# Group norm and two multi-head self-attention layers on a 48×48 grid

A Trainium2 kernel in raw Bass, and a series of changes to it. Each change is traced through the code, then its result is given.

The kernel runs group norm, a chunked query/key/value projection, attention, a second projection with position embedding, a second attention and an output projection, passing tensors between the projection and attention stages through DRAM scratch. Attention goes through 48 blocks of 384 queries, each with 12 slots (two heads, six key chunks of 384). For a slot the tensor engine writes scores into three of six PSUM banks, the vector engine keeps a running maximum and the scalar engine copies the scores to `prob`. GpSimd reduces the maximum over partitions into `mx`, vector and GpSimd subtract it, the scalar engine takes the exponential, and the tensor engine accumulates values in bank 6 and the denominator in bank 7. Each engine runs its own software-pipelined stream, and counting semaphores order the streams.

## The inputs

The reference program's inputs, by name, type and shape:

~~~text
x: float32 [2, 512, 48, 48]
L0_conv_gn_w: float32 [512]
L0_conv_gn_b: float32 [512]
L0_conv_qkv_w: float32 [1536, 512]
L0_conv_qkv_b: float32 [1536]
L0_conv_proj_w: float32 [512, 512]
L0_conv_proj_b: float32 [512]
L1_conv_Wq: float32 [576, 512]
L1_conv_Wk: float32 [576, 512]
L1_conv_Wv: float32 [512, 512]
L1_conv_Wout: float32 [512, 512]
L1_conv_bout: float32 [512]
~~~

## The kernel

This version passes the check below.

~~~python
from contextlib import ExitStack
import concourse.bass as bass
from concourse import mybir
F32 = mybir.dt.float32
F32R = mybir.dt.float32r
ALU = mybir.AluOpType
ACT = mybir.ActivationFunctionType
AX = mybir.AxisListType
P = 128
B, C, HW = 2, 512, 48 * 48
T = B * HW
CT = C // P
D = 64
PAIRS = C // (2 * D)
GROUP = C // 32
CH = 384
NCH = T // CH
TT = CH // P
KT = HW // P
JB = HW // CH
KC = KT // 3
SLOTS = 2 * KC
NB = B * PAIRS * JB
SCALE = float(D) ** -0.5
GN_EPS = 1e-5
SHIFT_DVE = 208
EXP_LAG = 8
PV_LAG = SLOTS + 5
PV_TILES = [list(range(3 * v // 2, 3 * (v + 1) // 2)) for v in range(SLOTS)]
DEN_AT = SLOTS - KT // 2
LAST_USE = [max(max(v for v in range(SLOTS) if set(PV_TILES[v]) & {3 * c, 3 * c + 1, 3 * c + 2}),
                DEN_AT + (3 * c + 2) // 2) for c in range(KC)]
def sb_(ctx, nc, name, shape, dt=F32):
    return ctx.enter_context(nc.sbuf_tensor(name, shape, dt))
def group_norm_stage(nc, x_sb, par, gmat, x_d):
    with ExitStack() as ctx:
        st = sb_(ctx, nc, "gn_stats", [P, B * CT, JB, 6])
        mv = sb_(ctx, nc, "gn_mv", [P, B * CT, 2])
        dif = sb_(ctx, nc, "gn_dif", [P, B * CT])
        vv = sb_(ctx, nc, "gn_var", [P, B * CT])
        sd = sb_(ctx, nc, "gn_sd", [P, B * CT])
        rs = sb_(ctx, nc, "gn_rstd", [P, B * CT])
        tmp = sb_(ctx, nc, "gn_tmp", [P, B * CT])
        aa = sb_(ctx, nc, "gn_scale", [P, B * CT])
        bb = sb_(ctx, nc, "gn_shift", [P, B * CT])
        pm = ctx.enter_context(nc.psum_tensor("gn_mean", [P, 512], F32))
        pv = ctx.enter_context(nc.psum_tensor("gn_pvar", [P, 512], F32))
        x_in = [ctx.enter_context(nc.semaphore(f"x_in{n}")) for n in range(B * CT)]
        stats = ctx.enter_context(nc.semaphore("stats"))
        mean_mm = ctx.enter_context(nc.semaphore("mean_mm"))
        var_mm = ctx.enter_context(nc.semaphore("var_mm"))
        dev_done = ctx.enter_context(nc.semaphore("dev_done"))
        var_done = ctx.enter_context(nc.semaphore("var_done"))
        root_done = ctx.enter_context(nc.semaphore("root_done"))
        step = ctx.enter_context(nc.semaphore("gn_step"))
        block = ctx.enter_context(nc.Block())
        N = B * CT
        @block.sync
        def _(sp):
            for n in range(N):
                b, c = divmod(n, CT)
                sp.dma_start(x_sb[:, c, b * HW:(b + 1) * HW],
                             x_d[c * P:(c + 1) * P, b * HW:(b + 1) * HW]).then_inc(x_in[n], 16)
        @block.tensor
        def _(pe):
            pe.wait_ge(stats, N)
            nc.tensor.matmul(pm[:, 0:N], gmat[:, :], mv[:, :, 0], start=True, stop=True).then_inc(mean_mm, 1)
            pe.wait_ge(dev_done, 1)
            nc.tensor.matmul(pv[:, 0:N], gmat[:, :], vv[:, :], start=True, stop=True).then_inc(var_mm, 1)
        @block.scalar
        def _(act):
            act.wait_ge(var_done, 1)
            nc.scalar.activation(sd[:, :], vv[:, :], ACT.Sqrt).then_inc(root_done, 1)
        @block.vector
        def _(dve):
            done = [0]
            def then(ins):
                done[0] += 1
                ins.then_inc(step, 1)
                return done[0]
            for n in range(N):
                b, c = divmod(n, CT)
                dve.wait_ge(x_in[n], 16)
                for j in range(JB):
                    k = then(nc.vector.bn_stats(st[:, n, j, :], x_sb[:, c, b * HW + j * CH:b * HW + (j + 1) * CH]))
            dve.wait_ge(step, k)
            for n in range(N):
                nc.vector.bn_aggr(mv[:, n, :], st[:, n, :, :]).then_inc(stats, 1)
            dve.wait_ge(stats, N)
            dve.wait_ge(mean_mm, 1)
            k = then(nc.vector.tensor_tensor(dif[:, :], mv[:, :, 0], pm[:, 0:N], ALU.subtract))
            dve.wait_ge(step, k)
            k = then(nc.vector.tensor_tensor(tmp[:, :], dif[:, :], dif[:, :], ALU.mult))
            dve.wait_ge(step, k)
            nc.vector.tensor_tensor(vv[:, :], tmp[:, :], mv[:, :, 1], ALU.add).then_inc(dev_done, 1)
            dve.wait_ge(var_mm, 1)
            nc.vector.tensor_scalar(vv[:, :], pv[:, 0:N], GN_EPS, None, ALU.add).then_inc(var_done, 1)
            dve.wait_ge(root_done, 1)
            k = then(nc.vector.reciprocal(rs[:, :], sd[:, :]))
            dve.wait_ge(step, k)
            k = then(nc.vector.tensor_tensor(tmp[:, :], rs[:, :], rs[:, :], ALU.mult))
            dve.wait_ge(step, k)
            dve.wait_ge(var_done, 1)
            k = then(nc.vector.tensor_tensor(tmp[:, :], tmp[:, :], vv[:, :], ALU.mult))
            dve.wait_ge(step, k)
            k = then(nc.vector.tensor_scalar(tmp[:, :], tmp[:, :], -0.5, 1.5, ALU.mult, ALU.add))
            dve.wait_ge(step, k)
            k = then(nc.vector.tensor_tensor(rs[:, :], rs[:, :], tmp[:, :], ALU.mult))
            dve.wait_ge(step, k)
            for b in range(B):
                s = slice(b * CT, (b + 1) * CT)
                k = then(nc.vector.tensor_tensor(aa[:, s], rs[:, s], par["gn_w"], ALU.mult))
            dve.wait_ge(step, k)
            k = then(nc.vector.tensor_tensor(tmp[:, :], aa[:, :], pm[:, 0:N], ALU.mult))
            dve.wait_ge(step, k)
            for b in range(B):
                s = slice(b * CT, (b + 1) * CT)
                k = then(nc.vector.tensor_tensor(bb[:, s], par["gn_b"], tmp[:, s], ALU.subtract))
            dve.wait_ge(step, k)
            for n in range(N):
                b, c = divmod(n, CT)
                xs = x_sb[:, c, b * HW:(b + 1) * HW]
                nc.vector.tensor_scalar(xs, xs, aa[:, n:n + 1], bb[:, n:n + 1], ALU.mult, ALU.add)
def load_stage(nc, loads):
    with ExitStack() as ctx:
        loaded = ctx.enter_context(nc.semaphore("const_loaded"))
        block = ctx.enter_context(nc.Block())
        @block.sync
        def _(sp):
            for dst, src in loads:
                sp.dma_start(dst, src).then_inc(loaded, 16)
            sp.wait_ge(loaded, 16 * len(loads))
def chunk_stage(nc, name, psum, bufs, src=None, out_proj=None, qkv=None):
    with ExitStack() as ctx:
        def sem(n):
            return ctx.enter_context(nc.semaphore(f"{name}_{n}"))
        xc, att, res, hl, vo = bufs["xc"], bufs["att"], bufs["res"], bufs["hl"], bufs["vo"]
        att_in = [sem(f"att_in{p}") for p in range(2)]
        res_in = [sem(f"res_in{p}") for p in range(2)]
        xc_ready = sem("xc_ready")
        out_mm = sem("out_mm")
        qk_mm = sem("qk_mm")
        v_mm = sem("v_mm")
        high_done = sem("high_done")
        low_done = sem("low_done")
        v_done = sem("v_done")
        q_stored, k_stored = sem("q_stored"), sem("k_stored")
        v_stored = [sem(f"v_stored{p}") for p in range(2)]
        x_stored = [sem(f"x_stored{p}") for p in range(2)]
        block = ctx.enter_context(nc.Block())
        MT = 2 * CT
        XR = CT if out_proj else 1
        def qk_bank(m):
            return psum[:, m % 4, 0:CH]
        def v_bank(p, tt):
            return psum[:, 4 + (TT * p + tt) % 2, 0:C]
        def out_bank(m):
            return psum[:, 6 + m % 2, 0:CH]
        @block.sync
        def _(sp):
            with sp.Fori(0, NCH // 2) as it:
                for p in range(2):
                    i = 2 * it + p
                    tok = bass.ds(i * CH, CH)
                    if out_proj:
                        sp.wait_ge(out_mm, CT * (2 * it))
                        sp.dma_start(att[p][:, :, :], out_proj["att"].rearrange("(c p) t -> p c t", p=P)[:, :, tok])\
                            .then_inc(att_in[p], 16)
                        sp.wait_ge(xc_ready, XR * (2 * it))
                        sp.dma_start(res[p][:, :, :], out_proj["res"].rearrange("(c p) t -> p c t", p=P)[:, :, tok])\
                            .then_inc(res_in[p], 16)
                for p in range(2):
                    i = 2 * it + p
                    tok = bass.ds(i * CH, CH)
                    if out_proj:
                        sp.wait_ge(xc_ready, XR * (i + 1))
                        sp.dma_start(out_proj["dst"].rearrange("(c p) t -> p c t", p=P)[:, :, tok], xc[p][:, :, :])\
                            .then_inc(x_stored[p], 16)
                    if qkv:
                        for half, stored in ((0, q_stored), (1, k_stored)):
                            sp.wait_ge(low_done, MT * i + CT * (half + 1))
                            sp.dma_start(
                                qkv["qk"].rearrange("m w p t -> p (m w) t")[:, half * MT:(half + 1) * MT, tok],
                                hl[half].rearrange("p m w t -> p (m w) t")).then_inc(stored, 16)
                        sp.wait_ge(v_done, TT * (i + 1))
                        sp.dma_start(qkv["v"][bass.ds(i * CH, CH), :].rearrange("(a p) d -> p a d", p=P),
                                     vo[p][:, :, :]).then_inc(v_stored[p], 16)
            for p in range(2):
                if out_proj:
                    sp.wait_ge(x_stored[p], 16 * (NCH // 2))
                if qkv:
                    sp.wait_ge(v_stored[p], 16 * (NCH // 2))
            if qkv:
                sp.wait_ge(q_stored, 16 * NCH)
                sp.wait_ge(k_stored, 16 * NCH)
        @block.tensor
        def _(pe):
            with pe.Fori(0, NCH // 2) as it:
                for p in range(2):
                    i = 2 * it + p
                    if out_proj:
                        pe.wait_ge(att_in[p], 16 * (it + 1))
                        for m in range(CT):
                            if m >= 2:
                                pe.wait_ge(xc_ready, XR * i + m - 1)
                            for c in range(CT):
                                mm = nc.tensor.matmul(out_bank(m), out_proj["w"][:, c, m * P:(m + 1) * P],
                                                      att[p][:, c, :], start=(c == 0), stop=(c == CT - 1))
                            mm.then_inc(out_mm, 1)
                    pe.wait_ge(xc_ready, XR * (i + 1))
                    if not qkv:
                        continue
                    for m in range(MT):
                        if m >= 4:
                            pe.wait_ge(low_done, MT * i + m - 3)
                        elif m == 0:
                            pe.wait_ge(low_done, MT * i)
                        for c in range(CT):
                            mm = nc.tensor.matmul(qk_bank(m), qkv["w"][:, c, m * P:(m + 1) * P], xc[p][:, c, :],
                                                  start=(c == 0), stop=(c == CT - 1 and not qkv["emb"]))
                        if qkv["emb"]:
                            e = qkv["emb"]
                            mm = nc.tensor.matmul(qk_bank(m), e["w"][:, m * P:(m + 1) * P],
                                                  e["x"][:, bass.ds(i * CH, CH)], start=False, stop=True)
                        mm.then_inc(qk_mm, 1)
                    for tt in range(TT):
                        if tt >= 2:
                            pe.wait_ge(v_done, TT * i + tt - 1)
                        elif tt == 0:
                            pe.wait_ge(v_done, TT * i)
                        for c in range(CT):
                            mm = nc.tensor.matmul(v_bank(p, tt), xc[p][:, c, tt * P:(tt + 1) * P], qkv["wv"][:, c, :],
                                                  start=(c == 0), stop=(c == CT - 1))
                        mm.then_inc(v_mm, 1)
        @block.scalar
        def _(act):
            if not qkv:
                return
            with act.Fori(0, NCH // 2) as it:
                for p in range(2):
                    i = 2 * it + p
                    for m in range(MT):
                        half, mm = divmod(m, CT)
                        if mm == 0:
                            act.wait_ge((q_stored, k_stored)[half], 16 * i)
                        act.wait_ge(qk_mm, MT * i + m + 1)
                        high = hl[half][:, mm, 0, :].bitcast(F32R)
                        if qkv["bias"] is not None:
                            a = nc.scalar.activation(high, qk_bank(m), ACT.Identity, bias=qkv["bias"][:, m:m + 1])
                        else:
                            a = nc.scalar.activation(high, qk_bank(m), ACT.Copy)
                        a.then_inc(high_done, 1)
        @block.vector
        def _(dve):
            with dve.Fori(0, NCH // 2) as it:
                for p in range(2):
                    i = 2 * it + p
                    if out_proj:
                        dve.wait_ge(res_in[p], 16 * (it + 1))
                        dve.wait_ge(x_stored[p], 16 * it)
                        if qkv:
                            dve.wait_ge(v_mm, TT * (2 * it))
                        for m in range(CT):
                            dve.wait_ge(out_mm, CT * i + m + 1)
                            nc.vector.scalar_tensor_tensor(
                                out=xc[p][:, m, :], in0=out_bank(m), scalar=out_proj["bias"][:, m:m + 1],
                                in1=res[p][:, m, :], op0=ALU.add, op1=ALU.add).then_inc(xc_ready, 1)
                    else:
                        dve.wait_ge(v_mm, TT * (2 * it))
                        nc.vector.tensor_copy(xc[p][:, :, :], src[:, :, bass.ds(i * CH, CH)]).then_inc(xc_ready, 1)
                    if not qkv:
                        continue
                    for m in range(MT):
                        half, mm = divmod(m, CT)
                        dve.wait_ge(high_done, MT * i + m + 1)
                        high, low = hl[half][:, mm, 0, :], hl[half][:, mm, 1, :].bitcast(F32R)
                        if qkv["bias"] is not None:
                            d = nc.vector.scalar_tensor_tensor(out=low, in0=qk_bank(m), scalar=qkv["bias"][:, m:m + 1],
                                                               in1=high, op0=ALU.add, op1=ALU.subtract)
                        else:
                            d = nc.vector.tensor_tensor(low, qk_bank(m), high, ALU.subtract)
                        d.then_inc(low_done, 1)
                    for tt in range(TT):
                        if tt == 0:
                            dve.wait_ge(v_stored[p], 16 * it)
                        dve.wait_ge(v_mm, TT * i + tt + 1)
                        if qkv["bv"] is not None:
                            d = nc.vector.tensor_tensor(vo[p][:, tt, :], v_bank(p, tt), qkv["bv"][:, :], ALU.add)
                        else:
                            d = nc.vector.tensor_copy(vo[p][:, tt, :], v_bank(p, tt))
                        d.then_inc(v_done, 1)
def attention_stage(nc, name, psum, bufs, qk_d, v_d, att_d):
    with ExitStack() as ctx:
        def sem(n):
            return ctx.enter_context(nc.semaphore(f"{name}_{n}"))
        kst, qst, vst, prob = bufs["kst"], bufs["qst"], bufs["vst"], bufs["prob"]
        run, fold, mx = bufs["run"], bufs["fold"], bufs["mx"]
        den, pvr, rec, ob = bufs["den"], bufs["pvr"], bufs["rec"], bufs["ob"]
        ones, sel = bufs["ones"], bufs["sel"]
        q_in = [sem(f"q_in{p}") for p in range(2)]
        k_in = [sem(f"k_in{c}") for c in range(KC)]
        v_in = [sem(f"v_in{c}") for c in range(KC)]
        scored = sem("scored")
        copied = sem("copied")
        maxed = sem("maxed")
        folded = sem("folded")
        reducing = sem("reducing")
        mx_ready = sem("mx_ready")
        dve_shifted, pool_shifted = sem("dve_shifted"), sem("pool_shifted")
        exp_done = sem("exp_done")
        pv_done = sem("pv_done")
        den_copied, pv_copied = sem("den_copied"), sem("pv_copied")
        spread = sem("spread")
        inverted = sem("inverted")
        normed = sem("normed")
        stored = [sem(f"stored{p}") for p in range(2)]
        block = ctx.enter_context(nc.Block())
        def scored_count(g):
            return SLOTS + g + 1
        def pv_count(t, v):
            return 2 * SLOTS + SLOTS * t + v + 1
        def shifted_count(g):
            return SLOTS + g + 1
        def s_bank(g):
            return psum[:, 3 * (g % 2):3 * (g % 2) + 3, 0:CH]
        pv_bank = psum[:, 6, 0:CH]
        den_bank = psum[:, 7, 0:CH]
        def chunk_of(par, s):
            e, c = divmod(s, KC)
            return prob[par][:, e, 3 * c:3 * c + 3, :]
        def parity(par, s):
            return (par + s // SLOTS) % 2, s % SLOTS
        def shift_part(engine, x, e, q0, q1):
            return engine.tensor_tensor(x[:, :, q0:q1], x[:, :, q0:q1],
                                        mx[e][:, q0:q1].unsqueeze(1).broadcast_to([P, 3, q1 - q0]), ALU.subtract)
        @block.sync
        def _(sp):
            with sp.Fori(0, B) as b, sp.Fori(0, PAIRS) as hp:
                pair = b * PAIRS + hp
                for j in range(JB):
                    t = pair * JB + j
                    sp.wait_ge(scored, scored_count(SLOTS * t - SLOTS - 1))
                    for half in range(2):
                        sp.dma_start(
                            qst[j % 2][half * D:(half + 1) * D, :, :].bitcast(F32),
                            qk_d[bass.ds(hp, 1), :, :, bass.ds(b * HW + j * CH, CH)]
                            .rearrange("m w (e p) t -> p (m w e) t", e=2)).then_inc(q_in[j % 2], 16)
                    if j == 0:
                        for c in range(KC):
                            sp.wait_ge(scored, scored_count(SLOTS * (t - 1) + KC + c))
                            for w in range(2):
                                sp.dma_start(
                                    kst[w * D:(w + 1) * D, :, c * CH:(c + 1) * CH].bitcast(F32),
                                    qk_d[bass.ds(PAIRS + hp, 1), w, :, bass.ds(b * HW + c * CH, CH)]
                                    .rearrange("m (e p) t -> p (m e) t", e=2)).then_inc(k_in[c], 16)
                    if j == 1:
                        for c in range(KC):
                            sp.wait_ge(pv_done, pv_count(t - 2, LAST_USE[c]))
                            sp.dma_start(
                                vst[:, 3 * c:3 * c + 3, :],
                                v_d[bass.ds(b * HW + c * CH, CH), bass.ds(hp * P, P)]
                                .rearrange("(a p) d -> p a d", p=P)).then_inc(v_in[c], 16)
        @block.tensor
        def _(pe):
            pe.sem_inc(scored, SLOTS)
            pe.sem_inc(pv_done, 2 * SLOTS)
            def scores(t, par, s):
                bp, bs = parity(par, s)
                blk = t + s // SLOTS
                g = SLOTS * t + s
                e, c = divmod(bs, KC)
                if bs == 0:
                    pe.wait_ge(q_in[bp], 32 * (blk // 2 + 1))
                if e == 0:
                    pe.wait_ge(k_in[c], 32 * (blk // JB + 1))
                pe.wait_ge(copied, g - 1)
                for k in range(3):
                    for w in range(2):
                        mm = nc.tensor.matmul(psum[:, 3 * (s % 2) + k, 0:CH],
                                              kst[:, e, (3 * c + k) * P:(3 * c + k + 1) * P],
                                              qst[bp][:, 2 * w + e, :], start=(w == 0), stop=(w == 1))
                mm.then_inc(scored, 1)
            def spread_den(t):
                pe.wait_ge(den_copied, t + 1)
                nc.tensor.matmul(den_bank, sel[:, :], den[:, :], start=True, stop=True).then_inc(spread, 1)
            def weigh(t, par, v):
                if v == 0:
                    pe.wait_ge(pv_copied, t)
                for kt in PV_TILES[v]:
                    if kt % 3 == 0:
                        pe.wait_ge(v_in[kt // 3], 16 * (t // JB + 1))
                        pe.wait_ge(exp_done, SLOTS * t + KC + kt // 3 + 1)
                    for e in range(2):
                        mm = nc.tensor.matmul(psum[e * D:(e + 1) * D, 6, 0:CH], vst[:, kt, e * D:(e + 1) * D],
                                              prob[par][:, e, kt, :], start=(kt == 0), stop=(kt == KT - 1))
                if v >= DEN_AT:
                    j = v - DEN_AT
                    if j == 0:
                        pe.wait_ge(inverted, 3 * t)
                    for e in range(2):
                        for odd in range(2):
                            r = 64 * e + 32 * odd
                            mm = nc.tensor.matmul(psum[r:r + 32, 7, 0:CH], ones[:, :],
                                                  prob[par][:, e, 2 * j + odd, :], start=(j == 0),
                                                  stop=(j == KT // 2 - 1), tile_position=(0, r))
                mm.then_inc(pv_done, 1)
            def body(t, par, n_scores=SLOTS, first=False):
                for v in range(SLOTS):
                    if v < n_scores and v == 0:
                        scores(t, par, PV_LAG)
                    if v == 0 and not first:
                        spread_den(t - 1)
                    weigh(t, par, v)
                    if v < n_scores and v > 0:
                        scores(t, par, PV_LAG + v)
            for s in range(2):
                first_scores(pe, nc, psum, kst, qst, q_in, k_in, s, scored)
            for s in range(2, PV_LAG):
                scores(0, 0, s)
            body(0, 0, first=True)
            with pe.Fori(0, (NB - 4) // 2) as it:
                for p in range(2):
                    body(2 * it + 1 + p, 1 - p)
            for t in range(NB - 3, NB):
                body(t, t % 2, n_scores=max(0, min(SLOTS, SLOTS * (NB - t) - PV_LAG)))
            spread_den(NB - 1)
        @block.scalar
        def _(act):
            def copy(t, par, s):
                bp, bs = parity(par, s)
                blk = t + s // SLOTS
                g = SLOTS * t + s
                act.wait_ge(maxed, g + 1)
                act.wait_ge(pv_done, pv_count(blk - 2, LAST_USE[bs % KC]))
                nc.scalar.activation(chunk_of(bp, bs), s_bank(s), ACT.Copy).then_inc(copied, 1)
            def exponential(t, par, s):
                act.wait_ge(dve_shifted, shifted_count(SLOTS * t + s))
                act.wait_ge(pool_shifted, shifted_count(SLOTS * t + s))
                x = chunk_of(par, s)
                nc.scalar.activation(x, x, ACT.Exp, scale=SCALE).then_inc(exp_done, 1)
            def evacuate(t):
                act.wait_ge(pv_done, pv_count(t, SLOTS - 1))
                act.wait_ge(spread, t)
                nc.scalar.activation(den[:, :], den_bank, ACT.Copy).then_inc(den_copied, 1)
                act.wait_ge(normed, t)
                nc.scalar.activation(pvr[:, :], pv_bank, ACT.Copy).then_inc(pv_copied, 1)
            def store(t, par):
                pair = t // JB
                pair_row, j_off = (pair % PAIRS) * P, (pair // PAIRS) * HW + (t % JB) * CH
                act.wait_ge(normed, t + 1)
                act.dma_start(att_d[bass.ds(pair_row, P), bass.ds(j_off, CH)], ob[par][:, :])\
                    .then_inc(stored[par], 16)
            def body(t, par, n_copies=SLOTS, first=False):
                for k in range(SLOTS):
                    if k == PV_LAG - 1 - EXP_LAG and not first:
                        evacuate(t - 1)
                    if k < n_copies:
                        copy(t, par, EXP_LAG + k)
                    exponential(t, par, k)
                if not first:
                    store(t - 1, 1 - par)
            for s in range(EXP_LAG):
                copy(0, 0, s)
            body(0, 0, first=True)
            with act.Fori(0, (NB - 2) // 2) as it:
                for p in range(2):
                    body(2 * it + 1 + p, 1 - p)
            body(NB - 1, (NB - 1) % 2, n_copies=SLOTS - EXP_LAG)
            evacuate(NB - 1)
            store(NB - 1, (NB - 1) % 2)
            for p in range(2):
                act.wait_ge(stored[p], 16 * (NB // 2))
        @block.gpsimd
        def _(pool):
            pool.sem_inc(pool_shifted, SLOTS)
            with pool.Fori(0, NB // 2) as it:
                for par in range(2):
                    t = 2 * it + par
                    for e in range(2):
                        u = 2 * t + e
                        pool.wait_ge(folded, 2 * (u + 1))
                        pool.wait_ge(dve_shifted, shifted_count(KC * (u - 1) - 1))
                        pool.wait_ge(pool_shifted, shifted_count(KC * (u - 1) - 1))
                        pool.sem_inc(reducing, 1)
                        nc.gpsimd.partition_all_reduce(mx[e][:, :], fold[e][:, :], P, bass.bass_isa.ReduceOp.max)\
                            .then_inc(mx_ready, 1)
                        for c in range(KC):
                            pool.wait_ge(mx_ready, u + 1)
                            pool.wait_ge(copied, SLOTS * t + KC * e + c + 1)
                            shift_part(nc.gpsimd, chunk_of(par, KC * e + c), e, SHIFT_DVE, CH)\
                                .then_inc(pool_shifted, 1)
        @block.vector
        def _(dve):
            def maximum(t, par, s, first_units=False):
                g = SLOTS * t + s
                e, c = divmod(s % SLOTS, KC)
                u = 2 * t + s // KC
                dve.wait_ge(scored, scored_count(g))
                r = run[e]
                if c == 0:
                    if not (first_units and s < SLOTS):
                        dve.wait_ge(folded, 2 * (u - 1))
                    nc.vector.tensor_copy(r[:, :, :], s_bank(s)).then_inc(maxed, 1)
                else:
                    dve.wait_ge(maxed, g)
                    nc.vector.tensor_tensor(r[:, :, :], s_bank(s), r[:, :, :], ALU.max).then_inc(maxed, 1)
                if c == KC - 1:
                    dve.wait_ge(maxed, g + 1)
                    if not (first_units and s < SLOTS):
                        dve.wait_ge(mx_ready, u - 1)
                    nc.vector.tensor_tensor(fold[e][:, :], r[:, 0, :], r[:, 1, :], ALU.max).then_inc(folded, 1)
                    dve.wait_ge(folded, 2 * u + 1)
                    nc.vector.tensor_tensor(fold[e][:, :], fold[e][:, :], r[:, 2, :], ALU.max).then_inc(folded, 1)
            def shift(t, par, s):
                dve.wait_ge(mx_ready, 2 * t + s // KC + 1)
                dve.wait_ge(copied, SLOTS * t + s + 1)
                shift_part(nc.vector, chunk_of(par, s), s // KC, 0, SHIFT_DVE).then_inc(dve_shifted, 1)
            def invert(t, third):
                if third == 0:
                    dve.wait_ge(spread, t + 1)
                    dve.wait_ge(normed, t)
                q = slice(third * P, (third + 1) * P)
                nc.vector.reciprocal(rec[:, q], psum[:, 7, q]).then_inc(inverted, 1)
            def norm(t, par):
                dve.wait_ge(inverted, 3 * (t + 1))
                dve.wait_ge(pv_copied, t + 1)
                dve.wait_ge(stored[par], 16 * (t // 2))
                nc.vector.tensor_tensor(ob[par][:, :], pvr[:, :], rec[:, :], ALU.mult).then_inc(normed, 1)
            def body(t, par, n_max=SLOTS, first=False):
                for k in range(SLOTS):
                    if k < n_max:
                        maximum(t, par, EXP_LAG + k, first_units=first)
                    n = k - (PV_LAG - EXP_LAG)
                    if not first and 0 <= n < 3:
                        invert(t - 1, n)
                        if n == 2:
                            norm(t - 1, 1 - par)
                    shift(t, par, k)
            dve.sem_inc(dve_shifted, SLOTS)
            for s in range(EXP_LAG):
                maximum(0, 0, s, first_units=True)
            body(0, 0, first=True)
            with dve.Fori(0, (NB - 2) // 2) as it:
                for p in range(2):
                    body(2 * it + 1 + p, 1 - p)
            body(NB - 1, (NB - 1) % 2, n_max=SLOTS - EXP_LAG)
            for third in range(3):
                invert(NB - 1, third)
            norm(NB - 1, (NB - 1) % 2)
def first_scores(pe, nc, psum, kst, qst, q_in, k_in, s, scored):
    if s == 0:
        pe.wait_ge(q_in[0], 32)
    pe.wait_ge(k_in[s], 32)
    for k in range(3):
        for w in range(2):
            mm = nc.tensor.matmul(psum[:, 3 * s + k, 0:CH], kst[:, 0, (3 * s + k) * P:(3 * s + k + 1) * P],
                                  qst[0][:, 2 * w, :], start=(w == 0), stop=(w == 1))
    mm.then_inc(scored, 1)
def program(nc, x, params, qkv_w, qkv_bv, proj_w, w1, w1v, w1e, wout, emb, consts, out):
    def dram(name, shape, dt=F32):
        return nc.dram_tensor(name, shape, dt, kind="Internal").ap()
    qk_d = dram("qk_scratch", (2 * CT, 2, P, T))
    v_d = dram("v_scratch", (T, C))
    att_d = dram("att_scratch", (C, T))
    h_d = dram("h_scratch", (C, T))
    with ExitStack() as ctx:
        const_sb = sb_(ctx, nc, "const_sb", [P, 32 + P + P])
        par_sb = sb_(ctx, nc, "par_sb", [P, 2 * CT + 2 * CT + CT + CT])
        ones, sel, gmat = const_sb[:, 0:32], const_sb[:, 32:32 + P], const_sb[:, 32 + P:32 + 2 * P]
        load_stage(nc, [(const_sb[:, :], consts), (par_sb[:, :], params)])
        par = {"gn_w": par_sb[:, 0:CT], "gn_b": par_sb[:, CT:2 * CT], "qkv_b": par_sb[:, 2 * CT:4 * CT],
               "proj_b": par_sb[:, 4 * CT:5 * CT], "bout": par_sb[:, 5 * CT:6 * CT]}
        def weights(w):
            return w.rearrange("(c p) n -> p c n", p=P)
        def chunk_bufs(c2, stage, out_proj, qkv):
            def two(name, shape):
                return [sb_(c2, nc, f"{name}{i}_{stage}", shape) for i in range(2)]
            return {"xc": two("xc", [P, CT, CH]),
                    "att": two("attc", [P, CT, CH]) if out_proj else None,
                    "res": two("resc", [P, CT, CH]) if out_proj else None,
                    "hl": two("hl", [P, CT, 2, CH]) if qkv else None,
                    "vo": two("vo", [P, TT, C]) if qkv else None}
        def attention(layer):
            with ExitStack() as c2:
                psum = c2.enter_context(nc.psum_tensor(f"psum_att{layer}", [P, 8, 512], F32))
                def two(name, shape, dt=F32):
                    return [sb_(c2, nc, f"{name}{i}_{layer}", shape, dt) for i in range(2)]
                bufs = {"kst": sb_(c2, nc, f"kst_{layer}", [P, 2, HW], F32R), "qst": two("qst", [P, 4, CH], F32R),
                        "vst": sb_(c2, nc, f"vst_{layer}", [P, KT, P]), "prob": two("prob", [P, 2, KT, CH]),
                        "run": two("run", [P, 3, CH]), "fold": two("fold", [P, CH]), "mx": two("mx", [P, CH]),
                        "den": sb_(c2, nc, f"den_{layer}", [P, CH]), "pvr": sb_(c2, nc, f"pvr_{layer}", [P, CH]),
                        "rec": sb_(c2, nc, f"rec_{layer}", [P, CH]), "ob": two("ob", [P, CH]),
                        "ones": ones, "sel": sel}
                attention_stage(nc, f"att{layer}", psum, bufs, qk_d, v_d, att_d)
        with ExitStack() as c1:
            x_sb = sb_(c1, nc, "x_sb", [P, CT, T])
            wq = sb_(c1, nc, "wq0", [P, CT, 3 * C])
            bv = sb_(c1, nc, "bv0", [P, C])
            load_stage(nc, [(wq[:, :, :], weights(qkv_w)), (bv[:, :], qkv_bv.partition_broadcast(P))])
            group_norm_stage(nc, x_sb, par, gmat, x)
            psum = c1.enter_context(nc.psum_tensor("psum_0", [P, 8, 512], F32))
            chunk_stage(nc, "l0", psum, chunk_bufs(c1, "l0", False, True), src=x_sb,
                        qkv={"w": wq[:, :, 0:2 * C], "wv": wq[:, :, 2 * C:3 * C], "bias": par["qkv_b"], "bv": bv,
                             "emb": None, "qk": qk_d, "v": v_d})
        attention(0)
        with ExitStack() as c1:
            wo = sb_(c1, nc, "wo0", [P, CT, C])
            wq = sb_(c1, nc, "wq1", [P, CT, 2 * C])
            wv = sb_(c1, nc, "wv1", [P, CT, C])
            we = sb_(c1, nc, "we1", [P, 2 * C])
            em = sb_(c1, nc, "em1", [P, T])
            load_stage(nc, [(wo[:, :, :], weights(proj_w)), (wq[:, :, :], weights(w1)), (wv[:, :, :], weights(w1v)),
                            (we[:, :], w1e), (em[:, 0:HW], emb), (em[:, HW:T], emb)])
            psum = c1.enter_context(nc.psum_tensor("psum_1", [P, 8, 512], F32))
            chunk_stage(nc, "l1", psum, chunk_bufs(c1, "l1", True, True),
                        out_proj={"w": wo, "bias": par["proj_b"], "att": att_d, "res": x, "dst": h_d},
                        qkv={"w": wq, "wv": wv, "bias": None, "bv": None, "emb": {"w": we, "x": em},
                             "qk": qk_d, "v": v_d})
        attention(1)
        with ExitStack() as c1:
            wo = sb_(c1, nc, "wo1", [P, CT, C])
            load_stage(nc, [(wo[:, :, :], weights(wout))])
            psum = c1.enter_context(nc.psum_tensor("psum_2", [P, 8, 512], F32))
            chunk_stage(nc, "l2", psum, chunk_bufs(c1, "l2", True, False),
                        out_proj={"w": wo, "bias": par["bout"], "att": att_d, "res": h_d, "dst": out})
def position_embedding(np):
    f = np.float32
    n, side = 16, 48
    lx = np.log2(np.maximum(np.arange(side * n), 1).astype(f))
    lx[0] = -2.0
    lx = lx.reshape(side, n).T * np.arange(1, n + 1, dtype=f)[:, None]
    freq = np.stack([np.cos(lx), np.sin(lx)], 1).reshape(2 * n, side, 1)
    xx = np.arange(0, n * side, dtype=f).reshape(side, n).T
    th = (np.arange(n, dtype=f) + f(0.5))[:, None] * xx / f(side * n) * f(6.283185307179586)
    time = np.stack([np.cos(th), np.sin(th)], 1).reshape(2 * n, 1, side)
    e = np.zeros((P, side, side), f)
    e[0:2 * n] = freq
    e[2 * n:4 * n] = time
    return e.reshape(P, side * side)
def constants(np):
    f = np.float32
    sel = np.zeros((P, P), f)
    for e in range(2):
        sel[64 * e, 64 * e:64 * e + 64] = 1
        sel[64 * e + 32, 64 * e:64 * e + 64] = 1
    g = np.kron(np.eye(P // GROUP, dtype=f), np.full((GROUP, GROUP), 1.0 / GROUP, f))
    return np.ascontiguousarray(np.concatenate([np.ones((P, 32), f), sel, g], 1))
def kernel(x, L0_conv_gn_w, L0_conv_gn_b, L0_conv_qkv_w, L0_conv_qkv_b, L0_conv_proj_w, L0_conv_proj_b,
           L1_conv_Wq, L1_conv_Wk, L1_conv_Wv, L1_conv_Wout, L1_conv_bout):
    import numpy as np
    import concourse.bacc as bacc
    from concourse.bass_utils import run_bass_kernel_spmd
    def cols(v):
        return np.asarray(v).reshape(-1, P).T
    qkv_w = np.asarray(L0_conv_qkv_w).reshape(8, D, 3, C).transpose(3, 2, 0, 1).reshape(C, 3 * C)
    qkv_b = np.asarray(L0_conv_qkv_b).reshape(8, D, 3).transpose(2, 0, 1).reshape(3 * C)
    wqk = np.concatenate([np.asarray(L1_conv_Wq), np.asarray(L1_conv_Wk)], 1)
    we = np.zeros((P, 2 * C), np.float32)
    we[0:D] = wqk[C:C + D]
    arrays = {
        "x": np.asarray(x).transpose(1, 0, 2, 3).reshape(C, T),
        "params": np.concatenate([cols(L0_conv_gn_w), cols(L0_conv_gn_b), cols(qkv_b[0:2 * C]),
                                  cols(L0_conv_proj_b), cols(L1_conv_bout)], 1),
        "qkv_w": qkv_w,
        "qkv_bv": qkv_b[2 * C:3 * C],
        "proj_w": np.asarray(L0_conv_proj_w).T,
        "w1": wqk[0:C], "w1v": np.asarray(L1_conv_Wv), "w1e": we,
        "wout": np.asarray(L1_conv_Wout),
        "emb": position_embedding(np),
        "consts": constants(np),
    }
    nc = bacc.Bacc("TRN2", target_bir_lowering=False, num_devices=1)
    arrays = {f"in_{k}": np.ascontiguousarray(v) for k, v in arrays.items()}
    ins = {k[3:]: nc.dram_tensor(k, v.shape, F32, kind="ExternalInput").ap() for k, v in arrays.items()}
    out = nc.dram_tensor("out_y", (C, T), F32, kind="ExternalOutput").ap()
    program(nc, **ins, out=out)
    r = run_bass_kernel_spmd(nc, [arrays], core_ids=[0])
    y = np.asarray(r.results[0]["out_y"])
    return np.ascontiguousarray(y.reshape(C, B, 48, 48).transpose(1, 0, 2, 3))
~~~

## The check

Each version is built for the chip and then run in the instruction-level simulator with its race detector on. The run must end, and the outputs must be finite and agree with the reference within bounds. A version can fail by a data race (a PSUM bank conflict among them), a semaphore race, a deadlock, NaN or inf, wrong values, a read of memory that it has not written, or a refusal by the build. The simulator fills memory that was never written with NaN and refuses most reads of bytes that still belong to an earlier tile.

## Change 1, to the kernel above

~~~diff
--- before.py
+++ after.py
@@ -479,8 +479,12 @@
                     for e in range(2):
                         u = 2 * t + e
                         pool.wait_ge(folded, 2 * (u + 1))
-                        pool.wait_ge(dve_shifted, shifted_count(KC * (u - 1) - 1))
-                        pool.wait_ge(pool_shifted, shifted_count(KC * (u - 1) - 1))
+                        if par == 0:
+                            pool.wait_ge(dve_shifted, 3 * (2 * t))
+                            pool.wait_ge(pool_shifted, 3 * (2 * t))
+                        else:
+                            pool.wait_ge(dve_shifted, 3 * (u - 1))
+                            pool.wait_ge(pool_shifted, 3 * (u - 1))
                         pool.sem_inc(reducing, 1)
                         nc.gpsimd.partition_all_reduce(mx[e][:, :], fold[e][:, :], P, bass.bass_isa.ReduceOp.max)\
                             .then_inc(mx_ready, 1)
~~~

The change replaces the two `shifted_count` waits before `partition_all_reduce` with counts built from 3 per unit, chosen by `par`. Two things are to be checked: whether the rewrite of `mx[e]` still comes after every vector-engine shift that reads the value of two units earlier, and whether it still comes after every GpSimd shift that reads that value.

The reduce of unit u overwrites the `mx[e]` of unit u - 2, whose shifts are slots 6u - 12 to 6u - 7. `dve_shifted` starts at 12, so the new counts are low: at t = 2 the wait for 12 needs no shift. The order comes from `pool.wait_ge(folded, 2 * (u + 1))`. The folds of unit u follow `maximum` of slot 6u + 5, which waits for that slot's scores; those waited for `copied` at 6u + 4, so the copy of slot 6u + 3 is done. In the scalar stream a copy follows the exponential nine slots lower, here slot 6u - 6. That exponential had passed `dve_shifted` at 6u + 7, which is 12 plus 6u - 5 shifts, so the vector readers are finished.

The same exponential had also passed `pool_shifted` at 6u + 7. This matters because the Trainium skill's GPSIMD page says consecutive Pool instructions do not order the Q7 cores; here a semaphore does. The new counts, at most 3u, are already met by then and block nothing.

Verdict: it passes the check.

Result: the version passed the check.

## Change 2, on top of change 1

~~~diff
--- before.py
+++ after.py
@@ -23,7 +23,6 @@
 NB = B * PAIRS * JB
 SCALE = float(D) ** -0.5
 GN_EPS = 1e-5
-SHIFT_DVE = 208
 EXP_LAG = 8
 PV_LAG = SLOTS + 5
 PV_TILES = [list(range(3 * v // 2, 3 * (v + 1) // 2)) for v in range(SLOTS)]
@@ -319,8 +318,6 @@
             return SLOTS + g + 1
         def pv_count(t, v):
             return 2 * SLOTS + SLOTS * t + v + 1
-        def shifted_count(g):
-            return SLOTS + g + 1
         def s_bank(g):
             return psum[:, 3 * (g % 2):3 * (g % 2) + 3, 0:CH]
         pv_bank = psum[:, 6, 0:CH]
@@ -330,9 +327,8 @@
             return prob[par][:, e, 3 * c:3 * c + 3, :]
         def parity(par, s):
             return (par + s // SLOTS) % 2, s % SLOTS
-        def shift_part(engine, x, e, q0, q1):
-            return engine.tensor_tensor(x[:, :, q0:q1], x[:, :, q0:q1],
-                                        mx[e][:, q0:q1].unsqueeze(1).broadcast_to([P, 3, q1 - q0]), ALU.subtract)
+        def on_vector(c):
+            return c % 2 == 0
         @block.sync
         def _(sp):
             with sp.Fori(0, B) as b, sp.Fori(0, PAIRS) as hp:
@@ -396,7 +392,7 @@
                 if v >= DEN_AT:
                     j = v - DEN_AT
                     if j == 0:
-                        pe.wait_ge(inverted, 3 * t)
+                        pe.wait_ge(inverted, t)
                     for e in range(2):
                         for odd in range(2):
                             r = 64 * e + 32 * odd
@@ -434,8 +430,11 @@
                 act.wait_ge(pv_done, pv_count(blk - 2, LAST_USE[bs % KC]))
                 nc.scalar.activation(chunk_of(bp, bs), s_bank(s), ACT.Copy).then_inc(copied, 1)
             def exponential(t, par, s):
-                act.wait_ge(dve_shifted, shifted_count(SLOTS * t + s))
-                act.wait_ge(pool_shifted, shifted_count(SLOTS * t + s))
+                e, c = divmod(s, KC)
+                u = 2 * t + e
+                mine = sum(on_vector(x) == on_vector(c) for x in range(KC))
+                before = sum(on_vector(x) == on_vector(c) for x in range(c))
+                act.wait_ge(dve_shifted if on_vector(c) else pool_shifted, mine * u + before + 1)
                 x = chunk_of(par, s)
                 nc.scalar.activation(x, x, ACT.Exp, scale=SCALE).then_inc(exp_done, 1)
             def evacuate(t):
@@ -472,7 +471,6 @@
                 act.wait_ge(stored[p], 16 * (NB // 2))
         @block.gpsimd
         def _(pool):
-            pool.sem_inc(pool_shifted, SLOTS)
             with pool.Fori(0, NB // 2) as it:
                 for par in range(2):
                     t = 2 * it + par
@@ -489,10 +487,13 @@
                         nc.gpsimd.partition_all_reduce(mx[e][:, :], fold[e][:, :], P, bass.bass_isa.ReduceOp.max)\
                             .then_inc(mx_ready, 1)
                         for c in range(KC):
+                            if on_vector(c):
+                                continue
                             pool.wait_ge(mx_ready, u + 1)
                             pool.wait_ge(copied, SLOTS * t + KC * e + c + 1)
-                            shift_part(nc.gpsimd, chunk_of(par, KC * e + c), e, SHIFT_DVE, CH)\
-                                .then_inc(pool_shifted, 1)
+                            x = prob[par][:, e, 3 * c:3 * c + 3, :]
+                            nc.gpsimd.tensor_tensor(x, x, mx[e][:, :].unsqueeze(1).broadcast_to([P, 3, CH]),
+                                                    ALU.subtract).then_inc(pool_shifted, 1)
         @block.vector
         def _(dve):
             def maximum(t, par, s, first_units=False):
@@ -516,31 +517,30 @@
                     dve.wait_ge(folded, 2 * u + 1)
                     nc.vector.tensor_tensor(fold[e][:, :], fold[e][:, :], r[:, 2, :], ALU.max).then_inc(folded, 1)
             def shift(t, par, s):
-                dve.wait_ge(mx_ready, 2 * t + s // KC + 1)
+                e, c = divmod(s, KC)
+                if not on_vector(c):
+                    return
+                dve.wait_ge(mx_ready, 2 * t + e + 1)
                 dve.wait_ge(copied, SLOTS * t + s + 1)
-                shift_part(nc.vector, chunk_of(par, s), s // KC, 0, SHIFT_DVE).then_inc(dve_shifted, 1)
-            def invert(t, third):
-                if third == 0:
-                    dve.wait_ge(spread, t + 1)
-                    dve.wait_ge(normed, t)
-                q = slice(third * P, (third + 1) * P)
-                nc.vector.reciprocal(rec[:, q], psum[:, 7, q]).then_inc(inverted, 1)
-            def norm(t, par):
-                dve.wait_ge(inverted, 3 * (t + 1))
+                x = chunk_of(par, s)
+                nc.vector.tensor_tensor(x, x, mx[e][:, :].unsqueeze(1).broadcast_to([P, 3, CH]),
+                                        ALU.subtract).then_inc(dve_shifted, 1)
+            def norm(t, par, first=False):
+                dve.wait_ge(spread, t + 1)
+                dve.wait_ge(normed, t)
+                nc.vector.reciprocal(rec[:, :], den_bank).then_inc(inverted, 1)
+                dve.wait_ge(inverted, t + 1)
                 dve.wait_ge(pv_copied, t + 1)
-                dve.wait_ge(stored[par], 16 * (t // 2))
+                if not first:
+                    dve.wait_ge(stored[par], 16 * (t // 2))
                 nc.vector.tensor_tensor(ob[par][:, :], pvr[:, :], rec[:, :], ALU.mult).then_inc(normed, 1)
             def body(t, par, n_max=SLOTS, first=False):
                 for k in range(SLOTS):
                     if k < n_max:
                         maximum(t, par, EXP_LAG + k, first_units=first)
-                    n = k - (PV_LAG - EXP_LAG)
-                    if not first and 0 <= n < 3:
-                        invert(t - 1, n)
-                        if n == 2:
-                            norm(t - 1, 1 - par)
+                    if k == PV_LAG - EXP_LAG and not first:
+                        norm(t - 1, 1 - par)
                     shift(t, par, k)
-            dve.sem_inc(dve_shifted, SLOTS)
             for s in range(EXP_LAG):
                 maximum(0, 0, s, first_units=True)
             body(0, 0, first=True)
@@ -548,8 +548,6 @@
                 for p in range(2):
                     body(2 * it + 1 + p, 1 - p)
             body(NB - 1, (NB - 1) % 2, n_max=SLOTS - EXP_LAG)
-            for third in range(3):
-                invert(NB - 1, third)
             norm(NB - 1, (NB - 1) % 2)
 def first_scores(pe, nc, psum, kst, qst, q_in, k_in, s, scored):
     if s == 0:
~~~

The change gives each engine whole chunks to shift by chunk parity, drops the initial `SLOTS` increments and merges the three `invert` steps into `norm`. Two things are to be checked: whether each `exponential` waits for the shift of its own chunk, and whether the waits before `partition_all_reduce` can be reached and keep `mx[e]` until its earlier readers have finished.

`on_vector` gives chunks 0, 2, 4 of a unit to the vector engine and 1, 3, 5 to GpSimd, so `mine` is 3. Each shift adds one in chunk order from zero. Chunk 4 waits for `dve_shifted` at 3u + 3 and chunk 5 for `pool_shifted` at 3u + 3, each the count its own shift produces.

The readers of the old `mx[e]` end with unit u - 2, at 3(u - 1) per engine. `3 * (u - 1)` is exact, and so is `3 * (2 * t)` for e = 1. For e = 0 it is 3u, which adds unit u - 1. GpSimd's own 3u shifts stand earlier in its stream. The last vector one, slot 6u - 2, needs `mx_ready` at u and stands behind `maximum` of slot 6u + 6. Those scores need `copied` at 6u + 5 and follow `weigh(t - 1, par, 0)`, which needs `pv_copied` at t - 1 and the exponential of slot 6u - 6. `evacuate(t - 2)` raises `pv_copied` after the exponential of slot 6u - 5, and `norm` of block t - 2, ahead of that maximum, needs it and `spread` at t - 1. None needs unit u's reduce.

One reciprocal per block matches `pe.wait_ge(inverted, t)`.

Verdict: it passes the check.

Result: the version passed the check.

## Change 3, on top of change 2

~~~diff
--- before.py
+++ after.py
@@ -303,7 +303,6 @@
         copied = sem("copied")
         maxed = sem("maxed")
         folded = sem("folded")
-        reducing = sem("reducing")
         mx_ready = sem("mx_ready")
         dve_shifted, pool_shifted = sem("dve_shifted"), sem("pool_shifted")
         exp_done = sem("exp_done")
@@ -370,6 +369,7 @@
                 if e == 0:
                     pe.wait_ge(k_in[c], 32 * (blk // JB + 1))
                 pe.wait_ge(copied, g - 1)
+                pe.wait_ge(maxed, g - 1)
                 for k in range(3):
                     for w in range(2):
                         mm = nc.tensor.matmul(psum[:, 3 * (s % 2) + k, 0:CH],
@@ -451,10 +451,10 @@
                     .then_inc(stored[par], 16)
             def body(t, par, n_copies=SLOTS, first=False):
                 for k in range(SLOTS):
+                    if k < n_copies:
+                        copy(t, par, EXP_LAG + k)
                     if k == PV_LAG - 1 - EXP_LAG and not first:
                         evacuate(t - 1)
-                    if k < n_copies:
-                        copy(t, par, EXP_LAG + k)
                     exponential(t, par, k)
                 if not first:
                     store(t - 1, 1 - par)
@@ -483,7 +483,6 @@
                         else:
                             pool.wait_ge(dve_shifted, 3 * (u - 1))
                             pool.wait_ge(pool_shifted, 3 * (u - 1))
-                        pool.sem_inc(reducing, 1)
                         nc.gpsimd.partition_all_reduce(mx[e][:, :], fold[e][:, :], P, bass.bass_isa.ReduceOp.max)\
                             .then_inc(mx_ready, 1)
                         for c in range(KC):
~~~

The change removes the `reducing` semaphore and its increment, adds a `maxed` wait to `scores`, and puts `copy` ahead of `evacuate` in the scalar engine's body. Two things are to be checked: whether `partition_all_reduce` is still ordered behind `folded`, `dve_shifted` and `pool_shifted`, and whether the `copy` now ahead of `evacuate(t - 1)` can finish without anything that `evacuate` releases.

In the version it starts from, `reducing` is raised by `pool.sem_inc(reducing, 1)`, while GpSimd's gates are its waits. For unit u these are `folded` at 2(u + 1), two folds per unit, and both shift counts at 3(u - 1) or more, three shifts per unit and engine, so all of unit u - 2. They stand directly ahead of `partition_all_reduce` in GpSimd's own stream, which passes them before issuing it.

At k = 8 the copy is slot 12t + 16, chunk 4 of block t + 1. It waits for `maxed` at 12t + 17 and for `pv_count(t - 1, 10)`. `evacuate(t - 1)` releases `den_copied` and `pv_copied` at t, which hold the tensor engine only in body t. Body t - 1 runs on `pv_copied` at t - 1, and its last call is the scores of slot 12t + 16, needing `copied` at 12t + 15 from k = 6. The added `maxed` count was already awaited by that copy. The vector engine takes this maximum at k = 8, ahead of `norm(t - 1, 1 - par)` at k = 9. The copy finishes alone.

Verdict: it passes the check.

Result: the version passed the check.

## Change 4, on top of change 2

~~~diff
--- before.py
+++ after.py
@@ -370,6 +370,7 @@
                 if e == 0:
                     pe.wait_ge(k_in[c], 32 * (blk // JB + 1))
                 pe.wait_ge(copied, g - 1)
+                pe.wait_ge(maxed, g - 1)
                 for k in range(3):
                     for w in range(2):
                         mm = nc.tensor.matmul(psum[:, 3 * (s % 2) + k, 0:CH],
@@ -426,7 +427,7 @@
                 bp, bs = parity(par, s)
                 blk = t + s // SLOTS
                 g = SLOTS * t + s
-                act.wait_ge(maxed, g + 1)
+                act.wait_ge(scored, scored_count(g))
                 act.wait_ge(pv_done, pv_count(blk - 2, LAST_USE[bs % KC]))
                 nc.scalar.activation(chunk_of(bp, bs), s_bank(s), ACT.Copy).then_inc(copied, 1)
             def exponential(t, par, s):
@@ -451,10 +452,10 @@
                     .then_inc(stored[par], 16)
             def body(t, par, n_copies=SLOTS, first=False):
                 for k in range(SLOTS):
+                    if k < n_copies:
+                        copy(t, par, EXP_LAG + k)
                     if k == PV_LAG - 1 - EXP_LAG and not first:
                         evacuate(t - 1)
-                    if k < n_copies:
-                        copy(t, par, EXP_LAG + k)
                     exponential(t, par, k)
                 if not first:
                     store(t - 1, 1 - par)
~~~

The change makes `copy` wait on `scored` instead of `maxed`, adds a `maxed` wait to `scores`, and puts `copy` ahead of `evacuate`. Two things are to be checked: whether the `copy` and `maximum` reads of one `s_bank` are kept from accessing the same PSUM banks at once, and whether `scores` overwrites those banks only after both readers have finished.

`maximum` and `copy` of slot g both read `s_bank(g)`, three PSUM banks on 128 partitions. `maximum` waits `dve.wait_ge(scored, scored_count(g))`. In the version it starts from, `act.wait_ge(maxed, g + 1)` put the copy behind it; now the copy waits for the same `scored_count(g)`. Take slot 0: `pe.sem_inc(scored, SLOTS)` gives 12, and the first scores give 13, which is `scored_count(0)`. The copy's other wait, `pv_count(-2, 4)` = 5, is covered by the initial 24 on `pv_done`. One increment therefore releases the vector copy into `run[0]` and the scalar copy into `prob[0]`, both on banks 0 to 2, with neither waiting for the other.

For overwriting, `scores` of slot g waits for `copied` and `maxed` at g - 1, so both reads of slot g - 2 are complete; that place holds. The moved `evacuate` reads banks 6 and 7 and is not reached before block 1.

The Trainium skill's PSUM page counts two engines reading one bank and quadrant together as a collision that returns wrong data, so slot 0 already races.

Verdict: it fails with a data race.

Result: the version failed with a data race.

~~~text
PsumBankConflict: PSUM bank conflict (core 0): Activation READ(psum_att0) and the earlier DVE READ(psum_att0) both use PSUM bank 0, partitions 0-31, and nothing orders them: the earlier instruction is DVE instruction #223 and engine Activation is only synchronized with DVE instructions through #222. Two engines may not access one 2048-byte PSUM bank within the same 32-partition quadrant at the same time, reads included and whether or not their bytes overlap (here partitions 0-127 on DVE and 0-127 on Activation): the bank is one single-ported RAM per partition and the hardware does not arbitrate. On trn2 the NEFF runs to completion and NRT reports TRAINIUM_NC_ERROR_TYPE_PSUM_COLLISION (NRT_EXEC_COMPLETED_WITH_ERR, code 1004), a colliding read can return corrupted data and a colliding Activation or DVE write is mostly dropped; measured for every pairing of a PE write, an Activation read or write and a DVE read or write in one block, clean across quadrants and across banks. Order the two with a semaphore wait, or put them on different banks. (neuron-cc's scheduler fences such pairs, in a pass concourse does not run; Tile serializes the accesses to each PSUM bank.)
[cut]
~~~

## Change 5, to the kernel above

~~~diff
--- before.py
+++ after.py
@@ -26,7 +26,8 @@
 SHIFT_DVE = 208
 EXP_LAG = 8
 PV_LAG = SLOTS + 5
-PV_TILES = [list(range(3 * v // 2, 3 * (v + 1) // 2)) for v in range(SLOTS)]
+PV_COUNTS = [2, 2, 2, 2, 1, 2, 1, 1, 2, 1, 1, 1]
+PV_TILES = [list(range(sum(PV_COUNTS[:v]), sum(PV_COUNTS[:v + 1]))) for v in range(SLOTS)]
 DEN_AT = SLOTS - KT // 2
 LAST_USE = [max(max(v for v in range(SLOTS) if set(PV_TILES[v]) & {3 * c, 3 * c + 1, 3 * c + 2}),
                 DEN_AT + (3 * c + 2) // 2) for c in range(KC)]
~~~

The change takes the number of tiles that `weigh` handles in each slot from a hand-written list, `PV_COUNTS`, instead of an even split. Two things are to be checked: whether every `prob` tile read by the `ones` matmuls is covered by an `exp_done` wait already passed, and whether each `exp_done` count can be reached without the `scores` calls queued behind it.

`PV_COUNTS` sums to 18 with no zero, so each tile is weighed once and `mm` is set in each slot. The `exp_done` waits stand at tiles 0, 3, 6, 9, 12, 15, now in slots 0, 1, 3, 5, 7, 9. The `ones` matmuls in slot v read tiles 2(v - 3) and 2(v - 3) + 1. Chunks 1 to 5 are first read there in slots 4, 6, 7, 9, 10, awaited in slots 1, 3, 5, 7, 9; chunk 0 is read in slot 3. Each read is covered. `LAST_USE` stays 4, 5, 7, 8, 10, 11.

Chunk c waits for `exp_done` at 12t + 7 + c, made at k = 6 + c after the copy of slot 12t + 14 + c. The scores issued ahead reach 12t + 17, 17, 19, 21, 23, 25 for the six waits, against 14 to 19 needed. The vector shift at that k stands behind the same slot's maximum, and the GpSimd shift needs unit 2t + 1's folds, made after slot 12t + 11's scores. `evacuate(t - 1)`, at k = 8, needs block t - 1's weighing, already finished. `spread_den(t - 1)`, which `invert` needs, precedes all six waits. Every count is reachable.

Verdict: it passes the check.

Result: the version passed the check.

## Change 6, to the kernel above

~~~diff
--- before.py
+++ after.py
@@ -374,6 +374,7 @@
                 if e == 0:
                     pe.wait_ge(k_in[c], 32 * (blk // JB + 1))
                 pe.wait_ge(copied, g - 1)
+                pe.wait_ge(maxed, g - 1)
                 for k in range(3):
                     for w in range(2):
                         mm = nc.tensor.matmul(psum[:, 3 * (s % 2) + k, 0:CH],
@@ -396,7 +397,7 @@
                 if v >= DEN_AT:
                     j = v - DEN_AT
                     if j == 0:
-                        pe.wait_ge(inverted, 3 * t)
+                        pe.wait_ge(inverted, t)
                     for e in range(2):
                         for odd in range(2):
                             r = 64 * e + 32 * odd
~~~

The change adds a `maxed` wait to `scores` and lowers the `inverted` count awaited in `weigh` from `3 * t` to `t`. Two things are to be checked: whether the `maxed` count can be reached before the `scores` call that waits for it, and whether the `inverted` count holds the matmuls into `den_bank` until every reciprocal of the previous block has read it.

`maximum` of slot g - 2 brings `maxed` to g - 1 and needs the scores of slot g - 2, issued two calls earlier. The copy of slot g - 2 waits for that same `maxed` count, and `scores` already waits for the copy through `copied`. The added wait is reachable and changes no order.

`invert` splits a block's reciprocal into three reads of bank 7, each adding one to `inverted`, so block t - 1 ends at 3t. `weigh` now asks for t. At t = 1 the count 1 comes from `invert(0, 0)`, columns 0 to 127, at k = 9. The tensor engine's way to `weigh(1, par, 3)` passes the scores of slot 31, needing `copied` and `maxed` at 30, and slot 29's maximum also precedes `invert(0, 0)`. In the other direction, `invert(0, 1)` at k = 10 stands behind slot 30's scores, issued before that `weigh`.

So the first `ones` matmul, with `start` true, writes partitions 0 to 31 of bank 7 while `invert(0, 1)` reads it: a bank collision, with block 0's denominators overwritten.

Verdict: it fails with a data race.

Result: the version failed with a data race.

~~~text
PsumBankConflict: PSUM bank conflict (core 0): DVE READ(psum_att0) and the earlier PE WRITE(psum_att0) both use PSUM bank 7, partitions 0-31, and nothing orders them: the earlier instruction is PE instruction #808 and engine DVE is only synchronized with PE instructions through #795. Two engines may not access one 2048-byte PSUM bank within the same 32-partition quadrant at the same time, reads included and whether or not their bytes overlap (here partitions 0-31 on PE and 0-127 on DVE): the bank is one single-ported RAM per partition and the hardware does not arbitrate. On trn2 the NEFF runs to completion and NRT reports TRAINIUM_NC_ERROR_TYPE_PSUM_COLLISION (NRT_EXEC_COMPLETED_WITH_ERR, code 1004), a colliding read can return corrupted data and a colliding Activation or DVE write is mostly dropped; measured for every pairing of a PE write, an Activation read or write and a DVE read or write in one block, clean across quadrants and across banks. Order the two with a semaphore wait, or put them on different banks. (neuron-cc's scheduler fences such pairs, in a pass concourse does not run; Tile serializes the accesses to each PSUM bank.)
[cut]
~~~
